# A change to a kernel

A Trainium2 kernel in raw Bass. Each change is traced through the code before it is run; then its result is given, and at the end why.

## The inputs

From the reference program:

~~~python
kernel_name = 'mk_adj_resnorm_d2_adj_r2_572d19'
_drawn_inputs = setup_inputs
def setup_inputs(seed: int=0):
    np.random.seed(seed)
    _w = jnp.asarray
    def _rec_inputs():
        import jax
        import jax.numpy as jnp
        _gk = jax.random.key(seed)
        x = -0.0002928 + 1 * jax.random.normal(jax.random.fold_in(_gk, 1), (8192, 128), jnp.float32)
        _a = jax.random.bernoulli(jax.random.fold_in(_gk, 2), 0.00195312, (8192, 8192))
        _a = jnp.logical_or(_a, jnp.swapaxes(_a, -1, -2))
        _a = jnp.logical_or(_a, jnp.eye(8192, dtype=bool))
        adj = _a.astype(jnp.int32)
        return (x, adj)
    x, adj = _rec_inputs()
    def _L0_gnn_setup():
        import jax, jax.numpy as jnp
        import numpy as np
        N = 8192
        F_IN = 128
        F_OUT = 128
        key = jax.random.key(seed)
        k1, k2, k3 = jax.random.split(key, 3)
        x = jax.random.normal(k1, (N, F_IN), dtype=jnp.float32)
        adj = jax.random.randint(k2, (N, N), 0, 2, dtype=jnp.int32)
        stdv = np.sqrt(6.0 / (2 * F_IN + F_OUT)).astype(np.float32)
        weight = jax.random.uniform(k3, (2 * F_IN, F_OUT), dtype=jnp.float32, minval=-stdv, maxval=stdv)
        bias = jnp.zeros((F_OUT,), dtype=jnp.float32)
        return {'x': x, 'adj': adj, 'weight': weight, 'bias': bias}
    _L0_gnn_all = _L0_gnn_setup()
    _L0_gnn_in = {k: v for k, v in _L0_gnn_all.items() if k in ('weight', 'bias')}
    del _L0_gnn_all
    def _L1_gnn_setup():
        import jax, jax.numpy as jnp
        import numpy as np
        N, IN_DIM, OUT_DIM = (4096, 128, 128)
        key = jax.random.key(seed)
        k1, k2, k3, k4 = jax.random.split(key, 4)
        x = jax.random.normal(k1, (N, IN_DIM), dtype=jnp.float32)
        adj = jax.random.randint(k2, (N, N), 0, 2, dtype=jnp.int32)
        W = jax.random.normal(k3, (OUT_DIM, IN_DIM), dtype=jnp.float32) / np.sqrt(IN_DIM)
        a = jax.random.normal(k4, (2 * OUT_DIM,), dtype=jnp.float32) / np.sqrt(2 * OUT_DIM)
        return {'x': x, 'adj': adj, 'W': W, 'a': a}
    _L1_gnn_all = _L1_gnn_setup()
    _L1_gnn_in = {k: v for k, v in _L1_gnn_all.items() if k in ('W', 'a')}
    del _L1_gnn_all
    return {'x': x, 'adj': adj, 'L0_gnn_weight': _L0_gnn_in['weight'], 'L0_gnn_bias': _L0_gnn_in['bias'], 'L1_gnn_W': _L1_gnn_in['W'], 'L1_gnn_a': _L1_gnn_in['a']}
def setup_inputs(seed=0):
    import zlib
    import numpy as np
    out = dict(_drawn_inputs(seed))
    spreads = {'L0_gnn_bias': (0.0, 0.1)}
    factors = {}
    for name, (base, spread) in spreads.items():
        noise = np.random.default_rng([zlib.crc32(name.encode()), seed]).standard_normal(out[name].shape)
        drawn = base * np.exp(spread * noise) if base else spread * noise
        out[name] = jnp.asarray(drawn.astype(out[name].dtype))
    for name, factor in factors.items():
        out[name] = (out[name] * factor).astype(out[name].dtype)
    return out
~~~

## The kernel

This version passes the check below. Parts that the changes do not touch are left out, as marked.

~~~python
import itertools
import math
from contextlib import ExitStack
import concourse.bass as bass
from concourse import mybir
def bass_two_graph_layers(
    nc: bass.Bass,
    x: bass.AP,
    adj: bass.AP,
    w0: bass.AP,
    b0: bass.AP,
    w1: bass.AP,
    a1: bass.AP,
    out: bass.AP,
):
    fp32, fp16, fp8 = mybir.dt.float32, mybir.dt.float16, mybir.dt.float8e4
    i32, u32 = mybir.dt.int32, mybir.dt.uint32
    ALU, ACT, AX = mybir.AluOpType, mybir.ActivationFunctionType, mybir.AxisListType
    N, F = x.shape
    P = 128
    QUAD = 32
    NQ = P // QUAD
    BYTES = 4
    JQ = N // NQ
    NB = JQ // (QUAD * BYTES)
    NBLK = NB * BYTES
    TILES = N // P
    GROUP = 4
    GROUPS = TILES // GROUP
    TW = NB * P
    SLOTS = 6
    CHECKS = 2
    QUARTERS = 4
    QBLK = NBLK // QUARTERS
    KEPT_F = F - 1
    COUNT = KEPT_F
    HCOLS = F
    GCOLS = F + 1
    XCOLS = 2 * F + 8
    LO = F
    FIRST_INLINE = 3
    EARLY = FIRST_INLINE * GROUP
    CATCH = 12
    CAUGHT = [2, 3, 4]
    CTILES = GROUP * len(CAUGHT)
    CWORDS = P * max(CAUGHT)
    def bands_of(g):
        return g - 1 if g >= FIRST_INLINE else 0
    def done_of(g):
        return bands_of(g) if g >= FIRST_INLINE else CAUGHT[g]
    XSCALE = 4096.0
    X_MAX, X_MIN = 15.0, 2.0 ** -14
    W_SHIFT = 8.0 * math.log(2.0)
    E_ABOVE = 3.0 * math.log(2.0)
    W_CAP = W_SHIFT + E_ABOVE + 0.01
    E_BELOW = 7.0
    W_NORM2 = 7.0
    EPS = 1e-5
    EDGE = [128.0, 128.0, 192.0, 144.0]
    KEPT_BIT = [4, 6, 2, 0]
    KEPT = [1 << bit for bit in KEPT_BIT]
    FOREIGN = 0x8A
    UNPACKED_BIT, UNPACKED = 4, 2.0 ** -5
    BIT_SCALE = [UNPACKED / edge for edge in EDGE]
    PAIRS = GROUPS // 2 - 1
    def every_byte(b):
        return b * 0x01010101
# ... lines 68 to 77 left out
    VERDICT = 8
    order_of = {g: j for j, g in enumerate(loads)}
    def last_turn(j):
        return turn_of[GROUP * loads[j] + GROUP - 1]
    def store_of(g):
        return g // 2 if g < 2 * PAIRS else g - PAIRS
    def stored_bit(g, c):
        return KEPT_BIT[c] + (g % 2 if g < 2 * PAIRS else 0)
    STORES = store_of(GROUPS - 1) + 1
    KEEP_UNTIL = {1: 8, 0: 12}
    store_order = [2, 3, 1, 4, 5, 0, 6, 7, 8]
    stored_at = {n: place for place, n in enumerate(store_order)}
    packed_dram = nc.dram_tensor("packed_adj", (STORES, P, TW), u32, kind="Internal").ap()
    part_dram = nc.dram_tensor("partial_sums", (GROUPS, P, GROUP * HCOLS), fp32, kind="Internal").ap()
    h_dram = nc.dram_tensor("g_h_rows", (N, GCOLS), fp32, kind="Internal").ap()
    x1_dram = nc.dram_tensor("g_x1_rows", (N, F), fp32, kind="Internal").ap()
    e_dram = nc.dram_tensor("g_e_row", (TILES, P), fp32, kind="Internal").ap()
    adj_chunks = adj.rearrange("i (a j) -> (i a) j", a=NQ)
    RUN = 2 * BYTES
    x_quarters = x.rearrange("(a s b w c) f -> s a w b (c f)", a=NQ, s=QUARTERS, b=NBLK // QUARTERS // RUN, w=QUAD, c=RUN)
# ... lines 98 to 107 left out
    with ctx:
        def sb(name, shape, dt):
            return ctx.enter_context(nc.sbuf_tensor(name, shape, dt))
        def ps(name):
            return ctx.enter_context(nc.psum_tensor(name, [P, 512], fp32))
        def sem(name):
            return ctx.enter_context(nc.semaphore(name))
# ... lines 115 to 129 left out
        c_lo = sb("caught_lo", [P, HCOLS], fp32)
# ... lines 131 to 154 left out
        verdict = sb("verdict", [1, 4], fp32)
        flag = sb("flag", [1, 1], i32)
        shift = sb("shift", [P, 1], fp32)
        top_row = sb("top_row", [P, 1], fp32)
        adj_flat = adj_in[:, :, :].rearrange("p s j -> p (s j)")
        packed_in = adj_flat[:, 0:4 * TW].bitcast(u32).rearrange("p (s w) -> p s w", s=4)
        part_in = adj_flat[:, 4 * TW:4 * TW + 5 * GROUP * HCOLS].bitcast(fp32).rearrange("p (s n) -> p s n", s=5)
        y_out = edges[:, :, :, :].rearrange("p h r j -> p (h r j)").bitcast(fp32)\
            .rearrange("p (s c f) -> p s c f", s=4, c=GROUP)
        weighted_rows = parts1[:, :, 0:2 * HCOLS]
        words_of_turn = [edgesT[:, 0, :], edgesT[:, 1, :], packed[:, 1, :], packed[:, 0, :]]
        def late_blocks(first, last):
            return parts1[:, first:last, :].rearrange("p n f -> p (n f)").bitcast(u32)
        words_of_pair = [late_blocks(48, 64)[:, 0:TW], late_blocks(32, 48)[:, 0:TW]] + [packed[:, 1, :]] * (PAIRS - 2)
        CBLOCK = 20
# ... lines 170 to 172 left out
        c_words = late[:, 0:ends[0]].rearrange("p (k w) -> p k w", k=2)
        c_part = late[:, ends[0]:ends[1]].bitcast(fp32).rearrange("p (c f) -> p c f", c=GROUP)
# ... lines 175 to 187 left out
        ps_catT = ps("ps_catT")
        ps_y = ps("ps_y")
        ps_x1T = ps("ps_x1T")
        ps_h = ps("ps_h")
        ps_small = ps("ps_small")
        sums = [ps_agg[0], ps_agg[1], ps_part, ps_y]
        ps_caught = ps_small
        xT = x_all
        ps_xT = [ps_catT, ps_x1T]
        ps_u = [ps_y, ps_h]
        ps_v = [ps_y, ps_part]
        g_banks = [ps_agg[1], ps_small]
        s_xfirst = sem("x_first_words_landed")
# ... lines 201 to 223 left out
        s_joined = sem("pair_joined")
# ... lines 225 to 266 left out
        s_cunp = sem("caught_words_unpacked")
        s_csum = sem("caught_summed")
        s_clo = sem("caught_lo_copied")
        s_ckept = sem("caught_kept")
        s_cst = sem("caught_stored")
        s_pkld = [sem(f"packed_landed{s}") for s in range(5)]
        s_partld = [sem(f"partial_landed{s}") for s in range(5)]
        s_unp = sem("unpacked")
        s_sum1 = sem("sum1_done")
        s_padd = sem("partial_added")
        s_sum1r = sem("sum1_read")
        s_rden = sem("rdenominator_made")
        s_z1 = sem("z1_made")
        s_z1last = sem("last_feature1_made")
# ... lines 281 to 313 left out
        def wait(eng, semaphore, count):
            if not isinstance(count, int) or count > 0:
                eng.wait_ge(semaphore, count)
        def wait_apart(eng, *waits):
            waits = [(semaphore, count if isinstance(count, int) else eng.to_reg(count)) for semaphore, count in waits]
            eng.wait_ge(s_fill, 1)
            for semaphore, count in waits:
                wait(eng, semaphore, count)
        def on(t, lag):
            return 0 <= t - lag < TILES
        def catching(t):
            return 0 <= t - CATCH < CTILES
        def inline(t):
            return EARLY <= t < TILES
        FIRST_AFTER = [8, 10, 12, 14]
        WARM = [6, 8]
        def v_groups(t):
            return [2 * t, 2 * t + 1] if 2 * t < GROUPS else []
        def contract(eng, bank, words, moving, blocks, first, last):
            rows = words.bitcast(fp8).rearrange("p (b i c) -> p b c i", i=P, c=BYTES)
            cols = moving.shape[2]
            for n in blocks:
                done = eng.matmul(bank[:, 0:cols], rows[:, n // BYTES, n % BYTES, :], moving[:, n, :],
                                  start=(n == first), stop=(n == last))
            return done
        def general_loop(eng, step):
            for layer in range(2):
                step(layer, 0)
                with eng.Fori(1, TILES) as t:
                    step(layer, t)
        def g_before(eng, layer, t):
            if layer == 0:
                wait(eng, g_hc, t)
            elif isinstance(t, int):
                eng.wait_ge(g_hc, TILES)
            else:
                eng.wait_ge(g_out, t)
        def exponents_at(g):
            return GROUP * g + 7 if g > 0 else 9
        def weighted_at(g):
            return exponents_at(g) + 1
        ALL_STORED = [16 * NQ * sum(1 for j in range(GROUPS - 1) if j % 4 == s) for s in range(4)]
        def load_first_words(eng, a):
            eng.dma_start(x_all[QUAD * a:QUAD * (a + 1), 0:RUN, :].rearrange("p c f -> p (c f)"),
                          x_quarters[0, a][:, 0, :]).then_inc(s_xfirst, 16)
        def load_x(eng, s, a, landed):
            first = 1 if s == 0 else 0
            eng.dma_start(x_all[QUAD * a:QUAD * (a + 1), QBLK * s + RUN * first:QBLK * (s + 1), :]
                          .rearrange("p (b c) f -> p b (c f)", c=RUN), x_quarters[s, a][:, first:, :])\
                .then_inc(landed, 16)
        def store_last_rows(eng, a):
            j = GROUPS - 1
            eng.dma_start(out_groups[loads[j]][a, :, GROUP - 1, :],
                          y_out[QUAD * a:QUAD * (a + 1), j % 4, GROUP - 1, :]).then_inc(s_outl, 16)
        @block.sync
        def _(sp):
# ... lines 370 to 376 left out
            def store_words(n):
                if n < PAIRS:
                    source, words = words_of_pair[n], slice(bands_of(2 * n) * P, TW)
                    sp.wait_ge(s_joined, n + 1)
                else:
                    g = n + PAIRS
                    source, words = packed[:, g % 2, :], slice(bands_of(g) * P, TW)
                    sp.wait_ge(s_pack, GROUP * (g + 1))
                wait(sp, s_pkst, 16 * stored_at[n])
                sp.dma_start(packed_dram[n][:, words], source[:, words]).then_inc(s_pkst, 16)
            def store_partial(g):
                sp.wait_ge(s_partk, GROUP * (g + 1) - EARLY)
                wait(sp, s_partst, 16 * (g - FIRST_INLINE))
                sp.dma_start(part_dram[g], partial[:, g % 2, :, :].rearrange("p c f -> p (c f)")).then_inc(s_partst, 16)
            def store_caught(k):
                sp.wait_ge(s_ckept, GROUP * (k + 1))
                sp.dma_start(part_dram[k], c_part[:, :, :].rearrange("p c f -> p (c f)")).then_inc(s_cst, 16)
            for g in range(GROUPS - 1):
                if g >= FIRST_INLINE:
                    store_partial(g)
                if g >= 2 * PAIRS or g % 2 == 1 and store_of(g) not in KEEP_UNTIL:
                    store_words(store_of(g))
                for n in KEEP_UNTIL:
                    if g == KEEP_UNTIL[n] - 1:
                        store_words(n)
                if 0 <= g - CATCH // GROUP < len(CAUGHT):
                    store_caught(g - CATCH // GROUP)
            sp.wait_ge(s_pkst, 16 * (STORES - 1))
            sp.wait_ge(s_check, CHECKS * (GROUPS - 1))
            words0 = slice(done_of(0) * P, TW)
            sp.dma_start(packed[:, 0, words0], packed_dram[store_of(0)][:, words0])\
                .then_inc(s_pkld[4], 16)
            store_words(STORES - 1)
            store_partial(GROUPS - 1)
            def load_group(j):
                g, s = loads[j], (j - 1) % 4
                words = slice(done_of(g) * P, TW)
                sp.wait_ge(s_pkst, 16 * (stored_at[store_of(g)] + 1))
                sp.dma_start(packed_in[:, s, words], packed_dram[store_of(g)][:, words]).then_inc(s_pkld[s], 16)
                if g >= FIRST_INLINE:
                    sp.wait_ge(s_partst, 16 * (g - FIRST_INLINE + 1))
                sp.dma_start(part_in[:, s, :], part_dram[g]).then_inc(s_partld[s], 16)
            def store_rows(j):
                sp.wait_ge(s_out, last_turn(j) + 1)
                for a in range(NQ):
                    sp.dma_start(out_groups[loads[j]][a], y_out[QUAD * a:QUAD * (a + 1), j % 4, :, :])\
                        .then_inc(s_outst[j % 4], 16)
            sp.wait_ge(s_conv, NQ * TILES)
            sp.wait_ge(s_cst, 16 * len(CAUGHT))
            sp.dma_start(part_in[:, 4, :], part_dram[0]).then_inc(s_partld[4], 16)
            for j in range(1, 5):
                load_group(j)
            store_rows(0)
            for j in range(1, GROUPS - 1, 2):
                if j + 4 < GROUPS:
# ... lines 432 to 453 left out
            with sp.Else():
                def step(layer, t):
# ... lines 456 to 464 left out
                    sp.dma_start(g_adj, adj_tiles[t]).then_inc(g_landed, 16)
                    sp.dma_start(g_x, (x_tiles if layer == 0 else x1_tiles)[t]).then_inc(g_xrow, 16)
                general_loop(sp, step)
        @block.scalar
        def _(act):
# ... lines 470 to 477 left out
            def copy_even_xT(j):
                act.wait_ge(s_xT, j + 1)
                act.activation(xT[:, GROUP * j:GROUP * (j + 1), :].rearrange("p c i -> p (c i)"), ps_xT[0][:, :],
                               ACT.Copy).then_inc(s_xTc[0], 1)
            def split_u(j):
                act.wait_ge(s_u, j + 1)
                act.activation(parts0[:, GROUP * j:GROUP * (j + 1), 0:KEPT_F],
                               ps_u[j % 2][:, :].rearrange("p (c f) -> p c f", c=GROUP)[:, :, 0:KEPT_F], ACT.Copy,
                               scale=XSCALE)\
                    .then_inc(s_hi0, 1)
            def convert(t, r):
                m = NQ * t + r
                act.wait_ge(s_adj[m % SLOTS], 16 * (m // SLOTS + 1))
                wait(act, s_tr, m - NQ + 1)
                act.activation(edges[:, r // 2, r % 2, :], adj_in[:, m % SLOTS, :], ACT.Copy,
                               scale=EDGE[t % GROUP], saturate=False).then_inc(s_conv, 1)
            def copy_x1T(t):
                act.wait_ge(s_x1T, t + 1)
                wait(act, s_h, t)
                act.activation(x1T[:, :], ps_x1T[:, 0:P], ACT.Copy).then_inc(s_x1Tc, 1)
            def copy_h(t):
                act.wait_ge(s_h, t + 1)
                wait(act, s_lo1, t // GROUP - 1)
                act.activation(h_row[:, t // GROUP % 2, t % GROUP, :], ps_h[:, 0:HCOLS], ACT.Copy).then_inc(s_hc, 1)
            def deviation(t):
                act.wait_ge(s_stats, t + 1)
                wait(act, s_rstd, t)
                act.activation(std[:, 0:1], mean_var[:, 0, 1:2], ACT.Sqrt, bias=eps[:, :]).then_inc(s_std, 1)
            def weights(g):
                e = h_row[:, g % 2, :, COUNT]
                act.wait_ge(s_exponent, g + 1)
                act.activation(e, e, ACT.Exp).then_inc(s_w, 1)
            def weighted_hi(g):
                act.wait_ge(s_wh, g + 1)
                if GROUP * g == CBLOCK:
                    act.wait_ge(s_cst, 16 * len(CAUGHT))
                for n in KEEP_UNTIL:
                    if g == KEEP_UNTIL[n]:
                        act.wait_ge(s_pkst, 16 * (stored_at[n] + 1))
                act.activation(parts1[:, GROUP * g:GROUP * (g + 1), 0:HCOLS], h_row[:, g % 2, :, :], ACT.Copy)\
                    .then_inc(s_hi1, 1)
            for j in range(GROUPS + 1):
# ... lines 520 to 525 left out
            act.wait_ge(s_w1T, 1)
            act.activation(w1T[:, 0:F + 1], ps_small[:, 0:F + 1], ACT.Copy).then_inc(s_w1Tc, 1)
            for t in range(TILES + 3):
                if on(t + 1, 0):
# ... lines 530 to 560 left out
            with act.Else():
                def step(layer, t):
# ... lines 563 to 566 left out
                    for c in range(NBLK // 4):
                        act.wait_ge(g_T, NBLK // 4 * u + c + 1)
                        wait(act, g_used, NBLK // 4 * u + c - 1)
                        act.activation(g_blockT[:, c % 2, :], g_banks[c % 2][:, :], ACT.Copy).then_inc(g_Tc, 1)
                    if layer == 0:
                        act.wait_ge(g_catT, t + 1)
                        act.activation(catT[:, :], ps_catT[:, 0:2 * P], ACT.Copy).then_inc(g_catTc, 1)
                    act.wait_ge(g_stats, u + 1)
                    act.activation(std[:, 0:1], mean_var[:, 0, 1:2], ACT.Sqrt, bias=eps[:, :]).then_inc(g_std, 1)
# ... lines 576 to 583 left out
        def _(pe):
# ... lines 585 to 596 left out
            def dense(j):
                pe.wait_ge(s_xTc[j % 2], j // 2 + 1)
                wait(pe, s_lo0, j - 1)
                for c in range(GROUP):
                    last = pe.matmul(ps_u[j % 2][:, c * F:(c + 1) * F], xT[:, GROUP * j + c, :], w0_agg[:, :],
                                     start=True, stop=True)
                last.then_inc(s_u, 1)
            def dense_self(j):
                if j == 0:
                    pe.wait_ge(s_self, 1)
                wait(pe, s_vkept, j - 1)
                for c in range(GROUP):
                    last = pe.matmul(ps_v[j % 2][:, c * F:(c + 1) * F], xT[:, GROUP * j + c, :], w0_self[:, :],
                                     start=True, stop=True)
                last.then_inc(s_v, 1)
# ... lines 612 to 622 left out
            pe.transpose(ps_small[:, 0:P], w1_sb[:, :], ident[:, :])
            pe.matmul(ps_small[:, F:F + 1], w1_sb[:, :], a2_sb[:, :], start=True, stop=True).then_inc(s_w1T, 1)
            def first_layer(t):
                pe.wait_ge(s_tr, NQ * (t + 1))
                wait(pe, s_z, t - 1)
                if t == 0:
                    pe.wait_ge(s_lo0, GROUPS)
                contract(pe, ps_agg[t % 2], edgesT[:, t % 2, :], parts0[:, :, 0:LO + KEPT_F],
                         range(NBLK), 0, NBLK - 1).then_inc(s_agg, 1)
            def transpose_x1(t):
                pe.wait_ge(s_x1, t + 1)
                wait(pe, s_x1Tc, t)
                pe.transpose(ps_x1T[:, 0:P], x_all[:, t, :], ident[:, :]).then_inc(s_x1T, 1)
            def hidden(t):
                if t == 0:
                    pe.wait_ge(s_w1c, 2)
                pe.wait_ge(s_x1Tc, t + 1)
                wait(pe, s_hc, t)
                pe.matmul(ps_h[:, 0:HCOLS], x1T[:, :], w1_cols[:, :], start=True, stop=True).then_inc(s_h, 1)
            def second_layer_inline(t):
                bands = bands_of(t // GROUP)
                if t == EARLY:
                    pe.wait_ge(s_vkept, GROUPS)
                pe.wait_ge(s_lo1, bands)
                wait(pe, s_partk, t - EARLY)
                contract(pe, ps_part, edgesT[:, t % 2, :], weighted_rows, range(0, bands * GROUP), 0, bands * GROUP - 1)\
                    .then_inc(s_part, 1)
            def caught(i):
                blocks = GROUP * CAUGHT[i // GROUP]
                if i == 0:
                    pe.wait_ge(s_shift, 1)
                pe.wait_ge(s_cunp, i + 1)
                wait(pe, s_ckept, i)
                contract(pe, ps_caught, c_words[:, i % 2, :], weighted_rows, range(blocks), 0, blocks - 1).then_inc(s_csum, 1)
            def second_layer(u, blocks):
                first = GROUP * done_of(turns[u] // GROUP)
                last = contract(pe, sums[u % 4], words_of_turn[u % 4], weighted_rows, blocks, first, NBLK - 1)
                if blocks[-1] == NBLK - 1:
                    last.then_inc(s_sum1, 1)
            for t in range(TILES):
# ... lines 663 to 665 left out
                if on(t, 3):
                    hidden(t - 3)
                for j in v_groups(t):
                    dense_self(j)
                if inline(t):
                    second_layer_inline(t)
                if catching(t):
                    caught(t - CATCH)
                if t == 7:
                    pe.wait_ge(s_max0, 1)
                    pe.transpose(ps_small[0:1, 0:P], gate[:, 7:8], ident[:, :]).then_inc(s_max0T, 1)
                if t == 8:
                    pe.wait_ge(s_neg, 1)
                    pe.matmul(ps_small[:, 0:1], ones[0:1, :], verdict[0:1, 2:3], start=True, stop=True)\
                        .then_inc(s_bc, 1)
            FIRST = GROUP * done_of(0)
            READY = GROUP * (GROUPS - 2)
# ... lines 683 to 720 left out
            with pe.Else():
                pe.wait_ge(s_sum1r, TILES)
                def step(layer, t):
# ... lines 724 to 728 left out
                    def blocks_product(c):
                        pe.wait_ge(g_Tc, NBLK // 4 * u + c + 1)
                        for b in range(4):
                            n = 4 * c + b
                            last = pe.matmul(ps_agg[0][:, 0:GCOLS], g_blockT[:, c % 2, b * P:(b + 1) * P],
                                             g_mat[:, n, :], start=(n == 0), stop=(n == NBLK - 1))
                        last.then_inc(g_used, 1)
                    for c in range(NBLK // 4):
                        wait(pe, g_Tc, NBLK // 4 * u + c - 1)
                        for b in range(4):
                            n = 4 * c + b
# ... lines 740 to 745 left out
                    if layer == 0:
                        pe.wait_ge(g_agg, t + 1)
                        pe.wait_ge(g_xrow, 16 * (t + 1))
                        pe.transpose(ps_catT[:, 0:P], agg[:, :], ident[:, :])
                        pe.transpose(ps_catT[:, P:2 * P], g_x, ident[:, :]).then_inc(g_catT, 1)
                        pe.wait_ge(g_catTc, t + 1)
                        pe.matmul(ps_y[:, 0:F], catT[:, 0:P], w0_sb[:, 0, :], start=True, stop=False)
# ... lines 753 to 761 left out
        def _(dve):
            def centre(out, values, place, width):
                total = feature_sum[:, place:place + 1].to_broadcast([P, width])
                return dve.scalar_tensor_tensor(out, total, -1.0 / F, values, ALU.mult, ALU.add)
# ... lines 766 to 776 left out
            def copy_odd_xT(j):
                dve.wait_ge(s_xT, j + 1)
                dve.tensor_copy(xT[:, GROUP * j:GROUP * (j + 1), :].rearrange("p c i -> p (c i)"), ps_xT[1][:, :])\
                    .then_inc(s_xTc[1], 1)
            def split_u_lo(j):
                blk = slice(GROUP * j, GROUP * (j + 1))
                dve.wait_ge(s_hi0, j + 1)
                dve.scalar_tensor_tensor(parts0[:, blk, LO:LO + KEPT_F],
                                         ps_u[j % 2][:, :].rearrange("p (c f) -> p c f", c=GROUP)[:, :, 0:KEPT_F],
                                         XSCALE, parts0[:, blk, 0:KEPT_F], ALU.mult, ALU.subtract).then_inc(s_lo0, 1)
            def keep_v(j):
                dve.wait_ge(s_v, j + 1)
                if j == 0:
                    dve.wait_ge(s_bias, 16)
                    dve.tensor_reduce(feature_sum[:, 2:3], bias[:, :], AX.X, ALU.add).then_inc(s_bsum, 1)
                    dve.wait_ge(s_bsum, 1)
                    centre(bias[:, :], bias[:, :], 2, F).then_inc(s_bsum, 1)
                    dve.wait_ge(s_bsum, 2)
                dve.tensor_tensor(x_all[:, GROUP * j:GROUP * (j + 1), :],
                                  ps_v[j % 2][:, :].rearrange("p (c f) -> p c f", c=GROUP),
                                  bias[:, :].rearrange("p (o f) -> p o f", o=1).to_broadcast([P, GROUP, F]),
                                  ALU.add).then_inc(s_vkept, 1)
            def w_norm():
                dve.wait_ge(s_const1, 16 * 2)
                dve.tensor_tensor(z[:, 0, :], w1_sb[:, :], w1_sb[:, :], ALU.mult).then_inc(s_norm, 1)
                dve.wait_ge(s_norm, 1)
                dve.tensor_reduce(gate[:, 6:7], z[:, 0, :], AX.X, ALU.add).then_inc(s_norm, 1)
            def w1_columns():
                dve.wait_ge(s_w1Tc, 1)
                dve.tensor_reduce(feature_sum[:, 3:4], w1T[:, 0:F], AX.X, ALU.add).then_inc(s_w1c, 1)
                dve.tensor_copy(w1_cols[:, COUNT:COUNT + 1], w1T[:, F:F + 1])
                dve.wait_ge(s_w1c, 1)
                centre(w1_cols[:, 0:KEPT_F], w1T[:, 0:KEPT_F], 3, KEPT_F).then_inc(s_w1c, 1)
            def transpose(t, r):
                dve.wait_ge(s_conv, NQ * t + r + 1)
                wait(dve, s_agg, t - 1)
                if inline(t - 2):
                    dve.wait_ge(s_part, t - 2 - EARLY + 1)
                src = edges[:, r // 2, r % 2, :].bitcast(u32).rearrange("p (g q h) -> p g h q", q=QUAD, h=2)
                dst = edgesT[:, t % 2, :].rearrange("p (b r i) -> p r b i", b=NB, r=NQ)
                dve.transpose(dst[:, r].rearrange("p (g h) i -> p g h i", h=2), src).then_inc(s_tr, 1)
            def pack(t):
                g, c = t // GROUP, t % GROUP
                dve.wait_ge(s_tr, NQ * (t + 1))
                bits, word = edgesT[:, t % 2, :], packed[:, g % 2, :]
                if c == 0:
                    if g % 2 == 0 or g // 2 - 1 in KEEP_UNTIL:
                        wait(dve, s_joined, g // 2)
                    elif g > 1:
                        dve.wait_ge(s_pkst, 16 * (stored_at[g // 2 - 1] + 1))
                    dve.tensor_single_scalar(word, bits, every_byte(KEPT[c] | FOREIGN), ALU.bitwise_and)\
                        .then_inc(s_pack, 1)
                else:
                    dve.wait_ge(s_pack, t)
                    dve.scalar_tensor_tensor(word, bits, every_byte(KEPT[c] | FOREIGN), word, ALU.bitwise_and,
                                             ALU.bitwise_or).then_inc(s_pack, 1)
            def check(g, part):
                width = TW // CHECKS
                dve.wait_ge(s_pack, GROUP * (g + 1))
                wait(dve, s_check, CHECKS * g + part)
                dve.scalar_tensor_tensor(stray[:, :], packed[:, g % 2, part * width:(part + 1) * width],
                                         every_byte(FOREIGN), stray[:, :],
                                         ALU.bitwise_and, ALU.bitwise_or).then_inc(s_check, 1)
            def join(p):
                words = slice(bands_of(2 * p) * P, TW)
                dve.wait_ge(s_pack, 2 * GROUP * (p + 1))
                dve.wait_ge(s_check, 2 * CHECKS * (p + 1))
                dve.scalar_tensor_tensor(words_of_pair[p][:, words], packed[:, 1, words], 1, packed[:, 0, words],
                                         ALU.logical_shift_left, ALU.bitwise_or).then_inc(s_joined, 1)
            def degree(t):
                dve.wait_ge(s_agg, t + 1)
                wait(dve, s_z, t)
                dve.reciprocal(rcount[:, :], ps_agg[t % 2][:, COUNT:COUNT + 1]).then_inc(s_rdeg, 1)
            def residual_lo(t):
                dve.wait_ge(s_rdeg, t + 1)
                if t % GROUP == 0:
                    dve.wait_ge(s_vkept, t // GROUP + 1)
                dve.scalar_tensor_tensor(agg_lo[:, 0:KEPT_F], ps_agg[t % 2][:, LO:LO + KEPT_F], rcount[:, :],
                                         x_all[:, t, 0:KEPT_F], ALU.mult, ALU.add).then_inc(s_aglo, 1)
            def residual(t):
                dve.wait_ge(s_aglo, t + 1)
                if t == 0:
                    dve.wait_ge(s_norm, 2)
                wait(dve, s_x1, t - 1)
                dve.scalar_tensor_tensor(z[:, t % 2, 0:KEPT_F], ps_agg[t % 2][:, 0:KEPT_F], rcount[:, :],
                                         agg_lo[:, 0:KEPT_F], ALU.mult, ALU.add).then_inc(s_z, 1)
            def last_feature(t):
                dve.wait_ge(s_z, t + 1)
                dve.tensor_reduce(z[:, t % 2, KEPT_F:F], z[:, t % 2, 0:KEPT_F], AX.X, ALU.add, negate=True)\
                    .then_inc(s_zlast, 1)
            def moments(t):
                dve.wait_ge(s_zlast, t + 1)
                dve.bn_stats(stats[:, 0, :], z[:, t % 2, :]).then_inc(s_bn, 1)
            def moments_joined(t):
                wait_apart(dve, (s_bn, t + 1))
                dve.bn_aggr(mean_var[:, 0, :], stats[:, 0, :]).then_inc(s_stats, 1)
            def normed(t):
                dve.wait_ge(s_std, t + 1)
                dve.reciprocal(rstd[:, 0:1], std[:, 0:1]).then_inc(s_rstd, 1)
                dve.wait_ge(s_rstd, t + 1)
                dve.tensor_scalar(x_all[:, t, :], z[:, t % 2, :], mean_var[:, 0, 0:1], rstd[:, 0:1],
                                  ALU.subtract, ALU.mult).then_inc(s_x1, 1)
            def keep_partial(t):
# ... lines 880 to 885 left out
                if c == 0:
                    wait(dve, s_partst, 16 * (g - FIRST_INLINE - 1))
                dve.scalar_tensor_tensor(partial[:, g % 2, c, :], ps_part[:, 0:HCOLS], BIT_SCALE[c], part_lo[:, :],
                                         ALU.mult, ALU.add).then_inc(s_partk, 1)
            def exponents(g):
                e = h_row[:, g % 2, :, COUNT]
                dve.wait_ge(s_hc, GROUP * (g + 1))
                dve.wait_ge(s_shift, 1)
                dve.tensor_copy(e_all[:, GROUP * g:GROUP * (g + 1)], e).then_inc(s_e, 1)
                dve.wait_ge(s_e, g + 1)
                dve.tensor_scalar(e, e, shift[:, :], W_CAP, ALU.add, ALU.min).then_inc(s_exponent, 1)
            def weighted(g):
                rows = h_row[:, g % 2, :, 0:KEPT_F]
                dve.wait_ge(s_w, g + 1)
                dve.tensor_tensor(rows, rows, h_row[:, g % 2, :, COUNT:F].to_broadcast([P, GROUP, KEPT_F]), ALU.mult)\
                    .then_inc(s_wh, 1)
            def weighted_lo(g):
                blk = slice(GROUP * g, GROUP * (g + 1))
                dve.wait_ge(s_hi1, g + 1)
                dve.tensor_tensor(parts1[:, blk, LO:LO + HCOLS], h_row[:, g % 2, :, :], parts1[:, blk, 0:HCOLS],
                                  ALU.subtract).then_inc(s_lo1, 1)
            def first_max():
                dve.wait_ge(s_hc, GROUP)
                dve.tensor_reduce(gate[:, 7:8], h_row[:, 0, :, COUNT], AX.X, ALU.max).then_inc(s_max0, 1)
            def first_shift():
                dve.wait_ge(s_max0T, 1)
                dve.tensor_reduce(top[0:1, 3:4], ps_small[0:1, 0:P], AX.X, ALU.max).then_inc(s_top0, 1)
                dve.wait_ge(s_top0, 1)
                dve.tensor_scalar(verdict[0:1, 2:3], top[0:1, 3:4], -1.0, W_SHIFT, ALU.mult, ALU.add)\
                    .then_inc(s_neg, 1)
            def keep_shift():
                dve.wait_ge(s_bc, 1)
                dve.tensor_copy(shift[:, :], ps_small[:, 0:1]).then_inc(s_shift, 1)
            def extremes(s):
                blk = slice(QBLK * s, QBLK * (s + 1))
                dve.tensor_reduce(x_big[:, blk], parts0[:, blk, 0:KEPT_F], AX.X, ALU.max, apply_absolute_value=True)\
                    .then_inc(s_xbig, 1)
            odd_groups = range(1, 2 * PAIRS, 2)
            def step(t):
# ... lines 925 to 948 left out
                    keep_partial(t - 1)
                joins = GROUP <= t < 2 * GROUP * PAIRS + GROUP and t % (2 * GROUP) == 0
                if on(t, 0) and not joins:
                    if t % (2 * GROUP) == 1 and t > 1:
                        pack(t - 1)
                    pack(t)
                if catching(t):
                    unpack_caught(t - CATCH)
                if catching(t - 1):
                    keep_caught(t - 1 - CATCH)
                if t // GROUP in odd_groups and t % GROUP == GROUP - 1:
                    check(t // GROUP, 0)
                if on(t, 1) and (t - 1) % GROUP == GROUP - 1 and (t - 1) // GROUP not in odd_groups:
                    check((t - 1) // GROUP, 0)
                if on(t, 2) and (t - 2) % GROUP == GROUP - 1 and (t - 2) // GROUP not in odd_groups:
                    check((t - 2) // GROUP, 1)
                if joins:
                    check(t // GROUP - 1, 1)
                    join(t // (2 * GROUP) - 1)
                if t > 1:
                    for j in v_groups(t - 1):
                        keep_v(j)
                if t == 0:
                    w_norm()
                    w1_columns()
                if t in (40, 44, 48, 52):
# ... lines 975 to 982 left out
                if t == 8:
                    first_shift()
            def one_tile(words, source, g, c):
                up, mask = UNPACKED_BIT - stored_bit(g, c), every_byte(1 << UNPACKED_BIT)
                if up == 0:
                    return dve.tensor_single_scalar(words, source, mask, ALU.bitwise_and)
                return dve.tensor_scalar(words, source, abs(up), mask,
                                         ALU.logical_shift_left if up > 0 else ALU.logical_shift_right, ALU.bitwise_and)
            def unpack_caught(i):
                k, c = i // GROUP, i % GROUP
                words = slice(0, P * CAUGHT[k])
                if c == 0:
                    dve.wait_ge(s_joined, store_of(k) + 1)
                wait(dve, s_csum, i - 1)
                one_tile(c_words[:, i % 2, words], words_of_pair[store_of(k)][:, words], k, c).then_inc(s_cunp, 1)
            def keep_caught(i):
                dve.wait_ge(s_csum, i + 1)
                wait(dve, s_ckept, i)
                if i % GROUP == 0:
                    wait(dve, s_cst, 16 * (i // GROUP))
                dve.tensor_copy(c_lo[:, :], ps_caught[:, LO:LO + HCOLS]).then_inc(s_clo, 1)
                dve.wait_ge(s_clo, i + 1)
                dve.tensor_tensor(c_part[:, i % GROUP, :], ps_caught[:, 0:HCOLS], c_lo[:, :], ALU.add)\
                    .then_inc(s_ckept, 1)
            def unpack(u):
                g, c = turns[u] // GROUP, turns[u] % GROUP
                j = order_of[g]
                words = slice(done_of(g) * P, TW)
                if j == 0:
                    source = packed[:, 0, :]
                    if c == 0:
                        dve.wait_ge(s_pkld[4], 16)
                else:
                    source = packed_in[:, (j - 1) % 4, :]
                    if c == 0:
                        dve.wait_ge(s_pkld[(j - 1) % 4], 16 * ((j - 1) // 4 + 1))
                if u == 0:
                    dve.wait_ge(s_agg, TILES - 1)
                    dve.wait_ge(s_part, TILES - 1 - EARLY)
                elif u == 1:
                    dve.wait_ge(s_agg, TILES)
                    dve.wait_ge(s_part, TILES - EARLY)
                elif u == 2:
                    dve.wait_ge(s_pkst, 16 * STORES)
                    dve.wait_ge(s_check, CHECKS * GROUPS)
                elif u == 3:
                    dve.wait_ge(s_unp, 3)
                else:
                    dve.wait_ge(s_sum1, u - 3)
                one_tile(words_of_turn[u % 4][:, words], source[:, words], g, c).then_inc(s_unp, 1)
            def sum_rows(u):
                t = turns[u]
                g, c = t // GROUP, t % GROUP
                bank = sums[u % 4]
                wait(dve, s_z1, u)
                s = part_slot(order_of[g])
                if c == 0:
                    dve.wait_ge(s_partld[s], 16 * partials_in_slot(order_of[g]))
                dve.wait_ge(s_sum1, u + 1)
                dve.tensor_tensor(zsum[:, :], bank[:, LO:LO + HCOLS], part_in[:, s, c * HCOLS:(c + 1) * HCOLS],
                                  ALU.add).then_inc(s_padd, 1)
                dve.wait_ge(s_padd, u + 1)
                dve.tensor_tensor(zsum[:, :], bank[:, 0:HCOLS], zsum[:, :], ALU.add).then_inc(s_sum1r, 1)
            def denominator(u):
                dve.wait_ge(s_sum1r, u + 1)
                dve.reciprocal(rcount[:, :], zsum[:, COUNT:COUNT + 1]).then_inc(s_rden, 1)
            def attended(u):
                dve.wait_ge(s_rden, u + 1)
                wait(dve, s_out, u - 1)
                dve.scalar_tensor_tensor(z[:, u % 2, 0:KEPT_F], zsum[:, 0:KEPT_F], rcount[:, :],
                                         x_all[:, turns[u], 0:KEPT_F], ALU.mult, ALU.add).then_inc(s_z1, 1)
            def last_feature1(u):
                dve.wait_ge(s_z1, u + 1)
                dve.tensor_reduce(z[:, u % 2, KEPT_F:F], z[:, u % 2, 0:KEPT_F], AX.X, ALU.add, negate=True)\
                    .then_inc(s_z1last, 1)
            def moments1(u):
                dve.wait_ge(s_z1last, u + 1)
                dve.bn_stats(stats[:, u % 2, :], z[:, u % 2, :]).then_inc(s_bn1, 1)
            def moments1_joined(u):
                wait_apart(dve, (s_bn1, u + 1))
                dve.bn_aggr(mean_var[:, u % 2, :], stats[:, u % 2, :]).then_inc(s_st1, 1)
            def scale1(u):
                s = u % 2
                dve.wait_ge(s_std1, u + 1)
                dve.reciprocal(rstd[:, s:s + 1], std[:, s:s + 1]).then_inc(s_rstd1, 1)
            def rows_out(u):
                g, c = turns[u] // GROUP, turns[u] % GROUP
                j = order_of[g]
                dve.wait_ge(s_rstd1, u + 1)
                if c == 0:
                    wait(dve, s_outst[j % 4], 16 * NQ * (j // 4))
                dve.tensor_scalar(y_out[:, j % 4, c, :], z[:, u % 2, :], mean_var[:, u % 2, 0:1],
                                  rstd[:, u % 2:u % 2 + 1], ALU.subtract, ALU.mult).then_inc(s_out, 1)
            def part_slot(j):
                return (j - 1) % 4 if j > 0 else 4
            def partials_in_slot(j):
                return sum(1 for i in range(j + 1) if part_slot(i) == part_slot(j))
# ... lines 1080 to 1096 left out
            def judge():
                dve.wait_ge(s_redT, 1)
                dve.tensor_reduce(top[0:1, 0:3], ps_small[0:1, 0:3 * P].rearrange("o (c p) -> o c p", p=P), AX.X,
                                  ALU.max).then_inc(s_top, 1)
                dve.wait_ge(s_top, 1)
                dve.tensor_scalar(verdict[0:1, 0:1], top[0:1, 0:1], top[0:1, 3:4], E_ABOVE, ALU.subtract, ALU.is_le)
# ... lines 1103 to 1107 left out
                dve.wait_ge(s_vord, 2)
                dve.tensor_scalar(flag[0:1, :], verdict[0:1, 3:4], 1.0, None, ALU.add).then_inc(s_flag, 1)
            for j in range(GROUPS + 1):
                if j < GROUPS and j % 2 == 1:
# ... lines 1112 to 1157 left out
                    def link(ins):
                        n[0] += 1
                        ins.then_inc(g_chain[layer], 1)
                        wait_apart(dve, (g_chain[layer], steps * t + n[0]))
# ... lines 1162 to 1217 left out
            def load(t, r):
                m = NQ * t + r
                first_row = JQ * r + QUAD * RUN * (t // RUN) + t % RUN
                wait(pool, s_conv, m - SLOTS + 1)
                pool.indirect_dma_start(adj_in[:, m % SLOTS, :], None, adj_chunks,
                                        bass.IndirectOffsetOnAxis(chunk[:, 0:1], 0),
                                        element_offset=first_row * N).then_inc(s_adj[m % SLOTS], 16)
# ... lines 1225 to 1245 left out
_INS = ['x', 'adj', 'L0_gnn_weight', 'L0_gnn_bias', 'L1_gnn_W', 'L1_gnn_a']
def kernel(**inputs):
# ... lines 1248 to 1253 left out
    for name in _INS:
        a = _np.ascontiguousarray(inputs[name])
        arrays[f"in_{name}_dram"] = a
        args.append(nc.dram_tensor(f"in_{name}_dram", a.shape, _mybir.dt.from_np(a.dtype), kind="ExternalInput").ap())
    out_shape = inputs['x'].shape
    args.append(nc.dram_tensor("out_0_dram", out_shape, _mybir.dt.float32, kind="ExternalOutput").ap())
# ... lines 1260 to 1263 left out
~~~

## The check

Each version is built for the chip and then run in the instruction-level simulator with its race detector on. The run must end, and the outputs must be finite and agree with the reference within bounds. A version can fail by a data race, a semaphore race, a deadlock, NaN or inf, wrong values, a read of memory that it has not written, or a refusal by the build. The simulator fills memory that was never written with NaN and refuses most reads of bytes that still belong to an earlier tile. The race detector takes semaphore waits and drains, with what follows from them, as order. Queue order serves between TensorE's matmuls and transposes, except in the row-tile case below; on another engine it does not order a compute instruction's write after an earlier compute instruction's read, whatever the distance. It also counts as data races, when nothing orders them, two engines on one PSUM bank and 32-partition quadrant, reads included; two matmuls from different row tiles of one tiling mode into one bank and quadrant; and two Pool instructions in which different Q7 cores both read or both write the same 16 partitions, the cores being counted from each operand's start partition. A wait on an engine's compute instruction covers its earlier compute instructions. Most reads of SBUF or PSUM bytes last written under another tensor's name are refused, padding included.

## Change 1, to the kernel above

~~~diff
--- before.py
+++ after.py
@@ -40,10 +40,13 @@
     LO = F
     FIRST_INLINE = 3
     EARLY = FIRST_INLINE * GROUP
-    CATCH = 12
-    CAUGHT = [2, 3, 4]
-    CTILES = GROUP * len(CAUGHT)
-    CWORDS = P * max(CAUGHT)
+    ROUNDS = [(0, 0, 2, 12, 2), (1, 0, 2, 14, 2), (2, 0, 3, 16, 1), (0, 2, 2, 20, 1), (1, 2, 3, 24, 1)]
+    CAUGHT = [max(first + bands for g, first, bands, at, by in ROUNDS if g == k) for k in range(FIRST_INLINE)]
+    CWORDS = P * max(bands for g, first, bands, at, by in ROUNDS)
+    SECOND = [k for k in range(len(ROUNDS)) if ROUNDS[k][1] > 0]
+    def caught_at(t):
+        return [(GROUP * k + c, k, c) for k, (g, first, bands, at, by) in enumerate(ROUNDS) for c in range(GROUP)
+                if t == at + c // by]
     def bands_of(g):
         return g - 1 if g >= FIRST_INLINE else 0
     def done_of(g):
@@ -88,7 +91,7 @@
     store_order = [2, 3, 1, 4, 5, 0, 6, 7, 8]
     stored_at = {n: place for place, n in enumerate(store_order)}
     packed_dram = nc.dram_tensor("packed_adj", (STORES, P, TW), u32, kind="Internal").ap()
-    part_dram = nc.dram_tensor("partial_sums", (GROUPS, P, GROUP * HCOLS), fp32, kind="Internal").ap()
+    part_dram = nc.dram_tensor("partial_sums", (GROUPS + len(SECOND), P, GROUP * HCOLS), fp32, kind="Internal").ap()
     h_dram = nc.dram_tensor("g_h_rows", (N, GCOLS), fp32, kind="Internal").ap()
     x1_dram = nc.dram_tensor("g_x1_rows", (N, F), fp32, kind="Internal").ap()
     e_dram = nc.dram_tensor("g_e_row", (TILES, P), fp32, kind="Internal").ap()
@@ -158,7 +161,7 @@
         top_row = sb("top_row", [P, 1], fp32)
         adj_flat = adj_in[:, :, :].rearrange("p s j -> p (s j)")
         packed_in = adj_flat[:, 0:4 * TW].bitcast(u32).rearrange("p (s w) -> p s w", s=4)
-        part_in = adj_flat[:, 4 * TW:4 * TW + 5 * GROUP * HCOLS].bitcast(fp32).rearrange("p (s n) -> p s n", s=5)
+        part_in = adj_flat[:, 4 * TW:4 * TW + 7 * GROUP * HCOLS].bitcast(fp32).rearrange("p (s n) -> p s n", s=7)
         y_out = edges[:, :, :, :].rearrange("p h r j -> p (h r j)").bitcast(fp32)\
             .rearrange("p (s c f) -> p s c f", s=4, c=GROUP)
         weighted_rows = parts1[:, :, 0:2 * HCOLS]
@@ -191,7 +194,7 @@
         ps_h = ps("ps_h")
         ps_small = ps("ps_small")
         sums = [ps_agg[0], ps_agg[1], ps_part, ps_y]
-        ps_caught = ps_small
+        ps_caught = [ps_small, ps_catT]
         xT = x_all
         ps_xT = [ps_catT, ps_x1T]
         ps_u = [ps_y, ps_h]
@@ -271,6 +274,8 @@
         s_cst = sem("caught_stored")
         s_pkld = [sem(f"packed_landed{s}") for s in range(5)]
         s_partld = [sem(f"partial_landed{s}") for s in range(5)]
+        s_partld2 = [sem(f"partial_of_second_round_landed{g}") for g in range(len(SECOND))]
+        s_pjoin = sem("rounds_added")
         s_unp = sem("unpacked")
         s_sum1 = sem("sum1_done")
         s_padd = sem("partial_added")
@@ -321,8 +326,8 @@
                 wait(eng, semaphore, count)
         def on(t, lag):
             return 0 <= t - lag < TILES
-        def catching(t):
-            return 0 <= t - CATCH < CTILES
+        def round_home(k):
+            return GROUPS + SECOND.index(k) if k in SECOND else ROUNDS[k][0]
         def inline(t):
             return EARLY <= t < TILES
         FIRST_AFTER = [8, 10, 12, 14]
@@ -390,17 +395,25 @@
                 sp.dma_start(part_dram[g], partial[:, g % 2, :, :].rearrange("p c f -> p (c f)")).then_inc(s_partst, 16)
             def store_caught(k):
                 sp.wait_ge(s_ckept, GROUP * (k + 1))
-                sp.dma_start(part_dram[k], c_part[:, :, :].rearrange("p c f -> p (c f)")).then_inc(s_cst, 16)
+                wait(sp, s_cst, 16 * k)
+                sp.dma_start(part_dram[round_home(k)], c_part[:, :, :].rearrange("p c f -> p (c f)")).then_inc(s_cst, 16)
+            def kept_at(k):
+                g, first, bands, at, by = ROUNDS[k]
+                return at + (GROUP - 1) // by + 1
             for g in range(GROUPS - 1):
+                for k in range(len(ROUNDS)):
+                    if GROUP * g < kept_at(k) < GROUP * (g + 1):
+                        store_caught(k)
                 if g >= FIRST_INLINE:
                     store_partial(g)
                 if g >= 2 * PAIRS or g % 2 == 1 and store_of(g) not in KEEP_UNTIL:
                     store_words(store_of(g))
                 for n in KEEP_UNTIL:
-                    if g == KEEP_UNTIL[n] - 1:
+                    if g == KEEP_UNTIL[n]:
                         store_words(n)
-                if 0 <= g - CATCH // GROUP < len(CAUGHT):
-                    store_caught(g - CATCH // GROUP)
+                for k in range(len(ROUNDS)):
+                    if kept_at(k) == GROUP * (g + 1):
+                        store_caught(k)
             sp.wait_ge(s_pkst, 16 * (STORES - 1))
             sp.wait_ge(s_check, CHECKS * (GROUPS - 1))
             words0 = slice(done_of(0) * P, TW)
@@ -422,7 +435,9 @@
                     sp.dma_start(out_groups[loads[j]][a], y_out[QUAD * a:QUAD * (a + 1), j % 4, :, :])\
                         .then_inc(s_outst[j % 4], 16)
             sp.wait_ge(s_conv, NQ * TILES)
-            sp.wait_ge(s_cst, 16 * len(CAUGHT))
+            sp.wait_ge(s_cst, 16 * len(ROUNDS))
+            for i, k in enumerate(SECOND):
+                sp.dma_start(part_in[:, 5 + i, :], part_dram[round_home(k)]).then_inc(s_partld2[i], 16)
             sp.dma_start(part_in[:, 4, :], part_dram[0]).then_inc(s_partld[4], 16)
             for j in range(1, 5):
                 load_group(j)
@@ -510,7 +525,7 @@
             def weighted_hi(g):
                 act.wait_ge(s_wh, g + 1)
                 if GROUP * g == CBLOCK:
-                    act.wait_ge(s_cst, 16 * len(CAUGHT))
+                    act.wait_ge(s_cst, 16 * len(ROUNDS))
                 for n in KEEP_UNTIL:
                     if g == KEEP_UNTIL[n]:
                         act.wait_ge(s_pkst, 16 * (stored_at[n] + 1))
@@ -647,13 +662,15 @@
                 wait(pe, s_partk, t - EARLY)
                 contract(pe, ps_part, edgesT[:, t % 2, :], weighted_rows, range(0, bands * GROUP), 0, bands * GROUP - 1)\
                     .then_inc(s_part, 1)
-            def caught(i):
-                blocks = GROUP * CAUGHT[i // GROUP]
+            def caught(i, k):
+                g, first, bands, at, by = ROUNDS[k]
+                blocks = range(GROUP * bands)
                 if i == 0:
                     pe.wait_ge(s_shift, 1)
                 pe.wait_ge(s_cunp, i + 1)
-                wait(pe, s_ckept, i)
-                contract(pe, ps_caught, c_words[:, i % 2, :], weighted_rows, range(blocks), 0, blocks - 1).then_inc(s_csum, 1)
+                wait(pe, s_ckept, i - 1)
+                contract(pe, ps_caught[i % 2], c_words[:, i % 2, :], weighted_rows[:, GROUP * first:NBLK, :],
+                         blocks, 0, blocks[-1]).then_inc(s_csum, 1)
             def second_layer(u, blocks):
                 first = GROUP * done_of(turns[u] // GROUP)
                 last = contract(pe, sums[u % 4], words_of_turn[u % 4], weighted_rows, blocks, first, NBLK - 1)
@@ -669,8 +686,8 @@
                     dense_self(j)
                 if inline(t):
                     second_layer_inline(t)
-                if catching(t):
-                    caught(t - CATCH)
+                for i, k, c in caught_at(t):
+                    caught(i, k)
                 if t == 7:
                     pe.wait_ge(s_max0, 1)
                     pe.transpose(ps_small[0:1, 0:P], gate[:, 7:8], ident[:, :]).then_inc(s_max0T, 1)
@@ -952,10 +969,6 @@
                     if t % (2 * GROUP) == 1 and t > 1:
                         pack(t - 1)
                     pack(t)
-                if catching(t):
-                    unpack_caught(t - CATCH)
-                if catching(t - 1):
-                    keep_caught(t - 1 - CATCH)
                 if t // GROUP in odd_groups and t % GROUP == GROUP - 1:
                     check(t // GROUP, 0)
                 if on(t, 1) and (t - 1) % GROUP == GROUP - 1 and (t - 1) // GROUP not in odd_groups:
@@ -965,6 +978,10 @@
                 if joins:
                     check(t // GROUP - 1, 1)
                     join(t // (2 * GROUP) - 1)
+                for i, k, c in caught_at(t):
+                    unpack_caught(i, k, c)
+                for i, k, c in caught_at(t - 1):
+                    keep_caught(i, k)
                 if t > 1:
                     for j in v_groups(t - 1):
                         keep_v(j)
@@ -988,21 +1005,21 @@
                     return dve.tensor_single_scalar(words, source, mask, ALU.bitwise_and)
                 return dve.tensor_scalar(words, source, abs(up), mask,
                                          ALU.logical_shift_left if up > 0 else ALU.logical_shift_right, ALU.bitwise_and)
-            def unpack_caught(i):
-                k, c = i // GROUP, i % GROUP
-                words = slice(0, P * CAUGHT[k])
+            def unpack_caught(i, k, c):
+                g, first, bands, at, by = ROUNDS[k]
+                source = words_of_pair[store_of(g)][:, P * first:P * (first + bands)]
                 if c == 0:
-                    dve.wait_ge(s_joined, store_of(k) + 1)
+                    dve.wait_ge(s_joined, store_of(g) + 1)
                 wait(dve, s_csum, i - 1)
-                one_tile(c_words[:, i % 2, words], words_of_pair[store_of(k)][:, words], k, c).then_inc(s_cunp, 1)
-            def keep_caught(i):
+                one_tile(c_words[:, i % 2, 0:P * bands], source, g, c).then_inc(s_cunp, 1)
+            def keep_caught(i, k):
                 dve.wait_ge(s_csum, i + 1)
                 wait(dve, s_ckept, i)
                 if i % GROUP == 0:
-                    wait(dve, s_cst, 16 * (i // GROUP))
-                dve.tensor_copy(c_lo[:, :], ps_caught[:, LO:LO + HCOLS]).then_inc(s_clo, 1)
+                    wait(dve, s_cst, 16 * k)
+                dve.tensor_copy(c_lo[:, :], ps_caught[i % 2][:, LO:LO + HCOLS]).then_inc(s_clo, 1)
                 dve.wait_ge(s_clo, i + 1)
-                dve.tensor_tensor(c_part[:, i % GROUP, :], ps_caught[:, 0:HCOLS], c_lo[:, :], ALU.add)\
+                dve.tensor_tensor(c_part[:, i % GROUP, :], ps_caught[i % 2][:, 0:HCOLS], c_lo[:, :], ALU.add)\
                     .then_inc(s_ckept, 1)
             def unpack(u):
                 g, c = turns[u] // GROUP, turns[u] % GROUP
@@ -1038,6 +1055,12 @@
                 s = part_slot(order_of[g])
                 if c == 0:
                     dve.wait_ge(s_partld[s], 16 * partials_in_slot(order_of[g]))
+                for i, k in enumerate(SECOND):
+                    if c == 0 and g == ROUNDS[k][0]:
+                        dve.wait_ge(s_partld2[i], 16)
+                        dve.tensor_tensor(part_in[:, s, :], part_in[:, s, :], part_in[:, 5 + i, :], ALU.add)\
+                            .then_inc(s_pjoin, 1)
+                        dve.wait_ge(s_pjoin, i + 1)
                 dve.wait_ge(s_sum1, u + 1)
                 dve.tensor_tensor(zsum[:, :], bank[:, LO:LO + HCOLS], part_in[:, s, c * HCOLS:(c + 1) * HCOLS],
                                   ALU.add).then_inc(s_padd, 1)
~~~

### Trace

1. The diff in order.
   - `ROUNDS` replaces `CATCH`; `CAUGHT`, `CWORDS` and `caught_at` follow.
   - `part_dram` gains two rows. `part_in` gains slots 5 and 6 in `adj_in`.
   - `ps_caught` becomes `[ps_small, ps_catT]`.
   - New semaphores are `s_partld2` (two) and `s_pjoin`.
   - SP: `store_caught` is reordered and chained, the `KEEP_UNTIL` stores move one group later, and two loads are added.
   - ACT: `weighted_hi` waits for five stores.
   - PE: `caught` has two banks and a block offset.
   - DVE: the catch calls move below the joins, `unpack_caught` and `keep_caught` change, and `sum_rows` adds the second partial in place.

2. Constants: N=8192, JQ=2048, NB=16, NBLK=64, GROUPS=16, TW=2048, PAIRS=7, HCOLS=128. CAUGHT = [4, 5, 3] and CWORDS = 384. The rounds run at t=12-13, 14-15, 16-19, 20-23 and 24-27, with i = 0..19. SECOND = [3, 4], with homes 16 and 17, inside the 18 rows. Coverage is bands 0-1 plus 2-3 for g=0, 0-1 plus 2-4 for g=1, and 0-2 for g=2. `done_of` restarts `second_layer` at blocks 16, 20 and 12, so nothing is counted twice or skipped.

3. Space. `part_in` ends at 8192 + 7*512 = 11776 words of `adj_flat`, which has 6*2048 = 12288. That fits. The caught words need 2*384 + 512 = 1280 words against 1536 before. The exact `ends` line is left out, but the total shrinks. Aliases in lines 175 to 187 are left out too.

4. Are the weighted rows ready for the later bands? `caught` has no `s_lo1` wait of its own. PE runs `second_layer_inline(t)` first, with `pe.wait_ge(s_lo1, bands)`: t=12 gives 2, t=16 gives 3, t=20 gives 4, t=24 gives 5. The rounds need groups up to 1, 2, 3 and 4 respectively. Round 4 uses `weighted_rows[:, 8:64]` with blocks 0..11, so absolute blocks 8..19, all in groups 2..4. Its words are `P*2:P*5`, the matching bands. Each count equals what the round reads.

5. Can the doubled rate overwrite a word buffer or a bank?
   - `unpack_caught(i)` waits for `s_csum` i-1, so caught(i-2), the last reader of `c_words[:, i % 2]`, is finished.
   - `caught(i)` waits for `s_ckept` i-1, so keep(i-2) has read bank i%2. The other bank may be read meanwhile, but it is a different bank.
   - Trips: DVE step 12 unpacks 0 and 1, and PE runs both without a keep. Step 13 unpacks 2 (csum 1) and 3 (csum 2), then keeps 0 and 1; PE at t=13 needs ckept 1 and 2. Step 14 needs csum 3 and 4, whose caught(3) was released in step 13.
   - A middle trip, step 17: unpack(9) needs csum 8, which is caught(7) of t=15. The last, step 28, keeps i=19 after PE t=27.
   - No DVE wait asks for a caught product of the same step.

6. Is `ps_catT` free at t=12? Its printed uses are the `xT` transposes, copied by ACT before `dense` through `s_xTc`, and the general branch, entered on PE after `s_sum1r` reaches TILES. `ps_small` was last read by `keep_shift`, and `pe.wait_ge(s_shift, 1)` at i=0 covers it. The Trainium skill's PSUM page names bank × quadrant as the unit of collision; each reuse has a semaphore between. Each contraction opens with `start` on block 0 and is alone in its bank.

7. Does round 2 at t=16 read pair 1 before the join? `unpack_caught(8)` waits for `s_joined` 2. `join(1)` is called at step 16, and the catch calls now follow it. In the old position this wait would have stuck; the move closes it. Pair 0 was joined at step 8.

8. Order of the caught stores. `kept_at` = 14, 16, 20, 24, 28. SP issues store 0 at the start of g=3, store 1 at the end of g=3, then stores 2, 3 and 4 at the ends of g=4, 5 and 6. DVE keep(4) at step 15 waits for `s_cst` 16; store 0 needs ckept 4 from step 14 and precedes `store_partial(3)`. Keep(8) at step 17 waits for 32; store 1 sits behind `store_partial(3)`, due at step 16. Keep(12) at 21 and keep(16) at 25 have stores due at steps 20 and 24, where `store_words(2)` needs join(2) of step 24. The chained `wait(sp, s_cst, 16 * k)` makes each threshold unambiguous.

9. Does `s_cst` 80 lock ACT? `weighted_hi(5)` first writes block 20, where the scratch begins. It waits for store 4, which needs ckept 20 and `store_partial(6)`, both fed at DVE step 28; `weighted_at(5)` is also 28. A `weighted_lo(5)` ahead of `keep_caught(19, 4)` in DVE order would lock. The DVE call sites of `weighted` and `weighted_lo` are among the left-out lines. What is printed: PE needs `s_lo1` 6 only at t=28, and its product is first needed by `keep_partial(28)` in step 29, so a legal place exists after the keep. ACT stops there only once `s_wh` is 6. This remains the open risk.

10. Later `KEEP_UNTIL` stores. SP order is now words 2 (g=5), 3 (g=7), 1 (g=8), 4 (9), 5 (11), 0 (12), 6 (13), 7 (14), 8, matching `store_order`. Words 1 sit behind `store_partial(8)`, fed at step 36; `weighted_hi(8)` belongs to step 40. Words 0 sit behind partial 12, fed at step 52; `weighted_hi(12)` belongs to 56. `pack(44)` needs words 4, due at step 40, and `pack(60)` needs words 6, due at 56. Both keep a margin.

11. The final addition. The second loads follow `s_conv` 256 and `s_cst` 80, so the old `adj_in` reads and the DRAM writes have ended. DVE waits for both landings, adds in SBUF, signals `s_pjoin`, and waits before the reads. `s_pjoin` i+1 needs group 0 before group 1; `loads` is left out, but the preload of `packed[:, 0]` and of slot 4 with group 0, which `unpack` and `part_slot` read at j == 0, makes group 0 first. The operands are fp32 of equal shape, 512 wide, both starting at partition 0. The addition is unscaled, as both partials use the same unpacked bit value. A later load of slot s is behind waits that come after this DVE wait.

12. `c_lo` is protected by the `s_ckept` i wait, and `c_part` by `s_cst` 16*k. `words0` and `load_group` start at the same `done_of` as `unpack` and `second_layer`, so no unloaded word is used.

13. Weighing: no race or wrong count follows from the printed lines. The riskiest new access is the reuse of scratch blocks 20 and up after round 4, closed by `act.wait_ge(s_cst, 16 * len(ROUNDS))`, with deadlock at step 28 the one possible failure. The forecast is that it passes.

Verdict before the run: it passes the check (chance of passing: 78 in 100).

### Result

The version passed the check. It also gave the right result on a Trainium2 chip.

## Why change 1 passed

A near version deadlocked:

~~~text
DeadlockException: Deadlock detected!
simulate(): machine quiescent with 24 timeline(s) still parked — deadlock:
  core 0 I-13134: parked on SemWait { wait: SyncWait { sync_type: semaphore, id: 183, ant_name: Some("caught_stored"), wait_mode: sem_ge_imm, wait_value: Some(16), wait_reg: None }, receive_overhead_ns: 7 }
  core 0 I-17625: parked on SemWait { wait: SyncWait { sync_type: semaphore, id: 131, ant_name: Some("quarter_converted"), wait_mode: sem_ge_imm, wait_value: Some(69), wait_reg: None }, receive_overhead_ns: 8 }
[cut]
~~~

From that version to this one:

~~~diff
--- before.py
+++ after.py
@@ -398,5 +398,11 @@
                 wait(sp, s_cst, 16 * k)
                 sp.dma_start(part_dram[round_home(k)], c_part[:, :, :].rearrange("p c f -> p (c f)")).then_inc(s_cst, 16)
+            def kept_at(k):
+                g, first, bands, at, by = ROUNDS[k]
+                return at + (GROUP - 1) // by + 1
             for g in range(GROUPS - 1):
+                for k in range(len(ROUNDS)):
+                    if GROUP * g < kept_at(k) < GROUP * (g + 1):
+                        store_caught(k)
                 if g >= FIRST_INLINE:
                     store_partial(g)
@@ -407,5 +413,5 @@
                         store_words(n)
                 for k in range(len(ROUNDS)):
-                    if g == ROUNDS[k][3] // GROUP:
+                    if kept_at(k) == GROUP * (g + 1):
                         store_caught(k)
             sp.wait_ge(s_pkst, 16 * (STORES - 1))
@@ -964,8 +970,4 @@
                         pack(t - 1)
                     pack(t)
-                for i, k, c in caught_at(t):
-                    unpack_caught(i, k, c)
-                for i, k, c in caught_at(t - 1):
-                    keep_caught(i, k)
                 if t // GROUP in odd_groups and t % GROUP == GROUP - 1:
                     check(t // GROUP, 0)
@@ -977,4 +979,8 @@
                     check(t // GROUP - 1, 1)
                     join(t // (2 * GROUP) - 1)
+                for i, k, c in caught_at(t):
+                    unpack_caught(i, k, c)
+                for i, k, c in caught_at(t - 1):
+                    keep_caught(i, k)
                 if t > 1:
                     for j in v_groups(t - 1):
~~~

The easiest place to break is the five rounds' reuse of the single `c_part`. `keep_caught(4)`, in DVE step 15, waits for `s_cst` 16. That increment comes from `store_caught(0)`, which needs `s_ckept` 4, reached in step 14. The new line `if GROUP * g < kept_at(k) < GROUP * (g + 1):` holds for `kept_at(0)` = 14 at g=3 and puts the store ahead of `store_partial(3)`.

The near version used `if g == ROUNDS[k][3] // GROUP:`, which placed the store after `store_partial(3)`. That needs `s_partk` 4, fed by `keep_partial(15)` in step 16, and DVE could not leave step 15. The message shows `caught_stored` parked at 16. I-13134 is likely this DVE wait, since its engine is not named.

The near order held a second lock, not run because the first came earlier: `unpack_caught(8)` waits for `s_joined` 2 in step 16, ahead of `join(1)` on the same queue. Placing the catch calls below the join removes it.

Double rate is safe because `wait(dve, s_csum, i - 1)` frees each word buffer and `wait(pe, s_ckept, i - 1)` each bank.

The rule comes from the code: an in-order queue must not wait for an increment that depends on its own later work. The message confirms it.

The trace in hindsight. The forecast was right. Step 8 decided it: it placed store 0 before `store_partial(3)` and matched it with keep(4) in step 15, exactly the near version's lock. Step 7 found the second one, `unpack_caught(8)` before `join(1)`. Step 13 ranked the ACT wait for `s_cst` 80 at step 28 as the riskiest, while the near version broke at step 15. Step 9 rested on the left-out call sites of `weighted` and `weighted_lo`, step 11 on the left-out `loads` and the later load order, and step 6 on the left-out transposes. The simulator pass settles those doubts for the checker; the separate chip run gave the right result there.

To carry over. When stores of a shared scratch buffer are queued among other stores, compare the step that feeds each earlier wait on that queue with the step at which the producer next waits for the scratch. When a consumer starts in the step of its join, check that the join is issued first.
